# Output stores moved to the sync queue, the scalar engine's chunk loop flattened, and the last two row blocks finished together

A Trainium2 kernel in raw Bass, reviewed for correctness before it was run.

## The reference

~~~python
import numpy as np
import jax
import jax.numpy as jnp
def _softmax(x, axis=-1):
    return jax.nn.softmax(x, axis=axis)
def _gelu(x):
    return jax.nn.gelu(x, approximate=True)
def _silu(x):
    return jax.nn.silu(x)
def _sigmoid(x):
    return jax.nn.sigmoid(x)
def _layernorm(x, axis=-1, eps=1e-05):
    m = jnp.mean(x, axis=axis, keepdims=True)
    v = jnp.var(x, axis=axis, keepdims=True)
    return (x - m) / jnp.sqrt(v + eps)
def _scatter_add(tgt, idx, src, axis=0):
    return tgt.at[idx].add(src)
def _segment_sum(src, seg, n):
    return jax.ops.segment_sum(src, seg, n)
kernel_name = 'mk_adj_resnorm_d1_adj_r2_907d80'
def setup_inputs(seed: int=0):
    np.random.seed(seed)
    _w = jnp.asarray
    def _rec_inputs():
        import jax
        import jax.numpy as jnp
        _gk = jax.random.key(seed)
        x = -0.000929 + 1 * jax.random.normal(jax.random.fold_in(_gk, 1), (8192, 64), jnp.float32)
        _w = (1.0 + jnp.arange(8192, dtype=jnp.float32)) ** (-0.5)
        _w = _w / _w.mean()
        _pij = jnp.clip(0.000244141 * _w[:, None] * _w[None, :], 0.0, 1.0)
        _a = jax.random.uniform(jax.random.fold_in(_gk, 2), (8192, 8192)) < _pij
        _a = jnp.logical_or(_a, jnp.eye(8192, dtype=bool))
        _af = _a.astype(jnp.float32)
        _af = _af * jax.random.uniform(jax.random.fold_in(_gk, 3), (8192, 8192), jnp.float32, 0.05, 1)
        adj = _af
        return (x, adj)
    x, adj = _rec_inputs()
    def _L0_gnn_setup():
        import jax, jax.numpy as jnp
        import numpy as np
        P_DROP = 0.1
        key = jax.random.key(seed)
        k1, k2, k3 = jax.random.split(key, 3)
        N, D = (8192, 64)
        x = jax.random.normal(k1, (N, D), dtype=jnp.float32)
        adj = jax.random.uniform(k2, (N, N), dtype=jnp.float32)
        u = jax.random.uniform(k3, (N, D), dtype=jnp.float32)
        return {'x': x, 'adj': adj, 'u': u}
    _L0_gnn_all = _L0_gnn_setup()
    _L0_gnn_in = {k: v for k, v in _L0_gnn_all.items() if k in ('u',)}
    del _L0_gnn_all
    return {'x': x, 'adj': adj, 'L0_gnn_u': _L0_gnn_in['u']}
def reference(x, adj, L0_gnn_u):
    import jax
    import jax.numpy as jnp
    def _L0_gnn_ref(x, adj, u):
        import jax, jax.numpy as jnp
        import numpy as np
        P_DROP = 0.1
        keep = (u >= P_DROP).astype(x.dtype)
        x_drop = x * keep / (1.0 - P_DROP)
        return jnp.matmul(adj, x_drop)
    x = _layernorm(x + _L0_gnn_ref(x, adj, L0_gnn_u), axis=-1)
    return x
_drawn_inputs = setup_inputs
def setup_inputs(seed=0):
    import zlib
    import numpy as np
    out = dict(_drawn_inputs(seed))
    spreads = {}
    factors = {}
    for name, (base, spread) in spreads.items():
        noise = np.random.default_rng([zlib.crc32(name.encode()), seed]).standard_normal(out[name].shape)
        drawn = base * np.exp(spread * noise) if base else spread * noise
        out[name] = jnp.asarray(drawn.astype(out[name].dtype))
    for name, factor in factors.items():
        out[name] = (out[name] * factor).astype(out[name].dtype)
    return out
~~~

## The kernel before

This version passed the check below.

~~~python
import concourse.bass as bass
from concourse import mybir
from contextlib import ExitStack
N = 8192
D = 64
P = 128
NB = N // P
COLS = 512
CHUNKS = N // COLS
J = COLS // P
SLOTS = 2
PB = NB // SLOTS
NARROW = 2
LAST_J = J // NARROW
LAST_COLS = LAST_J * P
LAST_PB = PB * COLS // LAST_COLS
LAST_SLOTS = NB // LAST_PB
FINAL = CHUNKS - 2 + NARROW
GROUP = 4
RING = 5
HALF = PB // 2
ROWS = (CHUNKS - 1) * SLOTS
HALVES = NB // HALF
P_DROP = 0.1
KEEP = 1.0 - P_DROP
EPS = 1e-5
PARTS = ((26, 21, 17), (14, 11, 9, 8, 6, 5, 4, 3, 2, 2))
def graph_layernorm(nc, x, adj, adj_last, u, out):
    fp32 = mybir.dt.float32
    ALU = mybir.AluOpType
    ACT = mybir.ActivationFunctionType
    AX_X = mybir.AxisListType.X
    ctx = ExitStack()
    with ctx:
        def sb(name, shape):
            return ctx.enter_context(nc.sbuf_tensor(name, shape, fp32))
        def pb(name, shape):
            return ctx.enter_context(nc.psum_tensor(name, shape, fp32))
        def sem(name):
            return ctx.enter_context(nc.semaphore(name))
        ring = sb("ring", [P, RING * HALF, COLS])
        x_sb = sb("x_sb", [P, NB, D])
        xdrop = sb("xdrop", [P, NB, D])
        node_sum = sb("node_sum", [P, 2, NB])
        late_free = sb("late_free", [P, 1])
        fold = sb("fold", [P, D])
        lift = sb("lift", [P, P])
        eps = sb("eps", [P, 1])
        eps_lifted = sb("eps_lifted", [P, 1])
        sums_T = sb("sums_T", [P, COLS])
        y = sb("y", [P, J, D])
        squares = sb("squares", [P, J, D])
        square_sum = sb("square_sum", [P, J])
        std = sb("std", [P, J])
        rstd = sb("rstd", [P, J])
        acc = [pb(f"acc{i}", [P, COLS]) for i in range(2)]
        folded = pb("folded", [P, J, D])
        lifted = pb("lifted", [P, LAST_J, COLS])
        narrow = ring[:, :, :].rearrange("p b i -> p (b i)").rearrange("p (b i) -> p b i", i=LAST_COLS)
        parts = [(m, sum(sizes[:n]), size) for m, sizes in enumerate(PARTS) for n, size in enumerate(sizes)]
        row_in = [sem(f"row_in{w}") for w in range(RING)]
        wrap_in = sem("wrap_in")
        late_in = sem("late_in")
        part_in = [sem(f"part_in{n}") for n in range(len(parts))]
        x_in = sem("x_in")
        u_in = sem("u_in")
        half_used = sem("half_used")
        narrow_done = sem("narrow_done")
        sums_copied = sem("sums_copied")
        half_copied = sem("half_copied")
        folded_ready = sem("folded_ready")
        y_ready = sem("y_ready")
        dropped = sem("dropped")
        fold_zero = sem("fold_zero")
        fold_half = sem("fold_half")
        fold_ready = sem("fold_ready")
        lift_zero = sem("lift_zero")
        lift_ready = sem("lift_ready")
        eps_ready = sem("eps_ready")
        masked = sem("masked")
        node_sum_ready = sem("node_sum_ready")
        x_centred = sem("x_centred")
        squares_ready = sem("squares_ready")
        var_ready = sem("var_ready")
        last_var = [sem(f"last_var{j}") for j in range(LAST_J)]
        std_ready = sem("std_ready")
        rstd_ready = sem("rstd_ready")
        rows_ready = sem("rows_ready")
        stored = sem("stored")
        block = ctx.enter_context(nc.Block())
        @block.sync
        def _(sp):
            sp.dma_start(x_sb[:, :, :], x[:, :, :]).then_inc(x_in, 16)
            sp.dma_start(xdrop[:, :, :], u[:, :, :]).then_inc(u_in, 16)
            def load(r, w, first, halves, arrived):
                place = (2 * w + first) % RING
                sp.dma_start(ring[:, place * HALF:(place + halves) * HALF, :],
                             adj[r, :, first * HALF:(first + halves) * HALF, :]).then_inc(arrived, 16)
            def whole(r, w):
                load(r, w, 0, 2, row_in[w])
            def wrapped(r, w):
                sp.wait_ge(half_used, r * 2 - (RING - 1))
                load(r, w, 0, 1, row_in[w])
                sp.wait_ge(half_used, r * 2 - (RING - 2))
                load(r, w, 1, 1, wrap_in)
            WRAP = RING // 2
            whole(0, 0)
            whole(1, 1)
            load(2, WRAP, 0, 1, row_in[WRAP])
            sp.wait_ge(half_used, 1)
            load(2, WRAP, 1, 1, wrap_in)
            for w in range(WRAP + 1, RING):
                sp.wait_ge(half_used, w * 2 - (RING - 2))
                whole(w, w)
            with sp.Fori(1, ROWS // RING - 1) as t:
                for w in range(RING):
                    r = t * RING + w
                    if w == WRAP:
                        wrapped(r, w)
                    else:
                        sp.wait_ge(half_used, r * 2 - (RING - 2))
                        whole(r, w)
            for w in range(RING):
                r = ROWS - RING + w
                if w == WRAP:
                    wrapped(r, w)
                elif w < RING - 1:
                    sp.wait_ge(half_used, r * 2 - (RING - 2))
                    whole(r, w)
                else:
                    sp.wait_ge(half_used, r * 2 - (RING - 2))
                    load(r, w, 0, 1, row_in[w])
                    load(r, w, 1, 1, late_in)
            for n, (m, b, size) in enumerate(parts):
                end = (m * LAST_PB + b + size - 1) // (2 * HALF)
                sp.wait_ge(half_used, 2 * ROWS - (RING - 1) + end)
                sp.dma_start(narrow[:, m * LAST_PB + b:m * LAST_PB + b + size, :],
                             adj_last[m, :, b:b + size, :]).then_inc(part_in[n], 16)
            sp.wait_ge(rows_ready, FINAL + LAST_J)
            sp.dma_start(out[:, NB - LAST_J:NB, :], x_sb[:, NB - LAST_J:NB, :]).then_inc(stored, 16)
        @block.gpsimd
        def _(pool):
            nc.gpsimd.memset(late_free[:, :], 0.0).then_inc(late_in, (ROWS // RING - 1) * 16)
            nc.gpsimd.memset(eps[:, :], EPS).then_inc(eps_ready, 1)
            nc.gpsimd.memset(eps_lifted[:, :], EPS * KEEP * KEEP).then_inc(eps_ready, 1)
            nc.gpsimd.memset(fold[:, :], 0.0).then_inc(fold_zero, 1)
            pool.wait_ge(fold_zero, 1)
            nc.gpsimd.affine_select(out=fold[:, :], in_=fold[:, :], compare_op=ALU.not_equal, fill=1.0, base=0,
                                    pattern=[[-1, D]], channel_multiplier=1).then_inc(fold_half, 1)
            pool.wait_ge(fold_half, 1)
            nc.gpsimd.affine_select(out=fold[:, :], in_=fold[:, :], compare_op=ALU.not_equal, fill=1.0, base=-D,
                                    pattern=[[-1, D]], channel_multiplier=1).then_inc(fold_ready, 1)
            nc.gpsimd.memset(lift[:, :], 0.0).then_inc(lift_zero, 1)
            pool.wait_ge(lift_zero, 1)
            nc.gpsimd.affine_select(out=lift[:, :], in_=lift[:, :], compare_op=ALU.not_equal, fill=KEEP, base=0,
                                    pattern=[[-1, P]], channel_multiplier=1).then_inc(lift_ready, 1)
        @block.tensor
        def _(pe):
            def products(i, piece, k0, blocks, cols):
                for b in range(blocks):
                    k = k0 + b
                    h = k % 2
                    last = nc.tensor.matmul(acc[i][D * h:D * h + D, 0:cols], xdrop[:, k, :], piece[:, b, :],
                                            start=(k < 2), stop=(k >= NB - 2))
                return last
            def fold_rows(c, nj=J):
                pe.wait_ge(sums_copied, c + 1)
                for j in range(nj):
                    last = nc.tensor.matmul(folded[:, j, :], sums_T[:, j * P:j * P + P], fold[:, :],
                                            start=True, stop=True)
                last.then_inc(folded_ready, 1)
            pe.wait_ge(fold_ready, 1)
            with pe.Fori(0, (CHUNKS - 1) // RING) as f:
                for v in range(RING):
                    for n in range(HALVES):
                        h = v * HALVES + n
                        cycle = f * (HALVES // 2) + h // (2 * RING)
                        w = h % (2 * RING) // 2
                        if h % 2 == 0:
                            pe.wait_ge(row_in[w], cycle * 16 + 16)
                        elif w == RING // 2:
                            pe.wait_ge(wrap_in, cycle * 16 + 16)
                        elif w == RING - 1:
                            pe.wait_ge(late_in, cycle * 16 + 16)
                        if v == 0:
                            pe.wait_ge(dropped, n + 1)
                        place = h % RING
                        products(0, ring[:, place * HALF:(place + 1) * HALF, :], n * HALF, HALF,
                                 COLS).then_inc(half_used, 1)
                    fold_rows(f * RING + v)
            for m in range(NARROW):
                for n, (of, k0, size) in enumerate(parts):
                    if of != m:
                        continue
                    pe.wait_ge(part_in[n], 16)
                    b = m * LAST_PB + k0
                    last = products(1 - m, narrow[:, b:b + size, :], k0, size, LAST_COLS)
                    if k0 + size == NB:
                        last.then_inc(narrow_done, 1)
                    if m and k0 == 0:
                        fold_rows(CHUNKS - 1, nj=LAST_J)
                        pe.wait_ge(lift_ready, 1)
                        pe.wait_ge(x_centred, HALVES)
                        for j in range(LAST_J):
                            nc.tensor.matmul(lifted[:, j, 0:D], lift[:, :], x_sb[:, NB - LAST_J + j, :],
                                             start=True, stop=False)
            pe.wait_ge(sums_copied, FINAL + 1)
            nc.tensor.matmul(lifted[:, 0, 0:D], sums_T[:, 0:P], fold[:, :],
                             start=False, stop=True).then_inc(folded_ready, 1)
            pe.wait_ge(half_copied, 1)
            nc.tensor.matmul(lifted[:, 1, 0:D], sums_T[:, P:2 * P], fold[:, :],
                             start=False, stop=True).then_inc(folded_ready, 1)
        @block.scalar
        def _(act):
            act.wait_ge(eps_ready, 2)
            def spread(c, nj=J):
                act.wait_ge(var_ready, c + 1)
                nc.scalar.activation(std[:, 0:nj], square_sum[:, 0:nj], ACT.Sqrt, bias=eps[:, :],
                                     scale=1.0 / D).then_inc(std_ready, 1)
            def wide(c, again=True):
                act.wait_ge(half_used, c * HALVES + HALVES)
                if again:
                    act.wait_ge(folded_ready, c)
                nc.scalar.copy(sums_T[:, :], acc[0][:, :]).then_inc(sums_copied, 1)
                spread(c)
            def store(c, first, blocks):
                act.wait_ge(rows_ready, c + 1)
                act.dma_start(out[:, bass.ds(first, blocks), :], x_sb[:, bass.ds(first, blocks), :]).then_inc(stored, 16)
            wide(0, again=False)
            for c in range(1, GROUP):
                wide(c)
            store(3, 0, GROUP * J)
            with act.Fori(1, CHUNKS // GROUP - 1) as g:
                for n in range(GROUP):
                    wide(g * GROUP + n)
                store(g * GROUP + (GROUP - 1), g * (GROUP * J), GROUP * J)
            for n in range(GROUP - 1):
                wide(CHUNKS - GROUP + n)
            act.wait_ge(narrow_done, 1)
            act.wait_ge(folded_ready, CHUNKS - 1)
            nc.scalar.copy(sums_T[:, 0:LAST_COLS], acc[1][:, 0:LAST_COLS]).then_inc(sums_copied, 1)
            spread(CHUNKS - 1, LAST_J)
            store(CHUNKS - 1, NB - GROUP * J, GROUP * J - LAST_J)
            act.wait_ge(narrow_done, 2)
            act.wait_ge(folded_ready, FINAL)
            nc.scalar.copy(sums_T[:, 0:P], acc[0][:, 0:P]).then_inc(sums_copied, 1)
            nc.scalar.copy(sums_T[:, P:2 * P], acc[0][:, P:2 * P]).then_inc(half_copied, 1)
            for j in range(LAST_J):
                act.wait_ge(folded_ready, FINAL + 1 + j)
                nc.scalar.activation(squares[:, j, :], lifted[:, j, 0:D], ACT.Square,
                                     accum_out=square_sum[:, j:j + 1]).then_inc(last_var[j], 1)
            for j in range(LAST_J):
                act.wait_ge(last_var[j], 1)
                nc.scalar.activation(std[:, j:j + 1], square_sum[:, j:j + 1], ACT.Sqrt, bias=eps_lifted[:, :],
                                     scale=1.0 / D).then_inc(std_ready, 1)
            act.wait_ge(stored, 16 * (CHUNKS // GROUP + 1))
        @block.vector
        def _(dve):
            def quarter(q):
                return slice(q * HALF, q * HALF + HALF)
            def centre(out, in_, q, which, ready):
                n = which * HALVES + q + 1
                nc.vector.reduce_sum(node_sum[:, which, quarter(q)], in_[:, quarter(q), :],
                                     AX_X).then_inc(node_sum_ready, 1)
                dve.wait_ge(node_sum_ready, n)
                sums = node_sum[:, which, quarter(q)].unsqueeze(2).to_broadcast([P, HALF, D])
                nc.vector.scalar_tensor_tensor(out=out[:, quarter(q), :], in0=sums, scalar=-1.0 / D,
                                               in1=in_[:, quarter(q), :], op0=ALU.mult,
                                               op1=ALU.add).then_inc(ready, 1)
            dve.wait_ge(x_in, 16)
            dve.wait_ge(u_in, 16)
            for q in range(HALVES):
                nc.vector.scalar_tensor_tensor(out=xdrop[:, quarter(q), :], in0=xdrop[:, quarter(q), :], scalar=P_DROP,
                                               in1=x_sb[:, quarter(q), :], op0=ALU.is_ge,
                                               op1=ALU.mult).then_inc(masked, 1)
                dve.wait_ge(masked, q + 1)
                centre(xdrop, xdrop, q, 0, dropped)
            for q in range(HALVES):
                centre(x_sb, x_sb, q, 1, x_centred)
            dve.wait_ge(x_centred, HALVES)
            def per_row(v, nj):
                return v[:, 0:nj].unsqueeze(2).to_broadcast([P, nj, D])
            def normalise(c, block0, nj=J):
                dve.wait_ge(folded_ready, c + 1)
                nc.vector.scalar_tensor_tensor(out=y[:, 0:nj, :], in0=folded[:, 0:nj, :],
                                               scalar=1.0 / KEEP, in1=x_sb[:, bass.ds(block0, nj), :],
                                               op0=ALU.mult, op1=ALU.add).then_inc(y_ready, 1)
                dve.wait_ge(y_ready, c + 1)
                nc.vector.tensor_tensor(squares[:, 0:nj, :], y[:, 0:nj, :], y[:, 0:nj, :],
                                        ALU.mult).then_inc(squares_ready, 1)
                dve.wait_ge(squares_ready, c + 1)
                nc.vector.reduce_sum(square_sum[:, 0:nj], squares[:, 0:nj, :], AX_X).then_inc(var_ready, 1)
                dve.wait_ge(std_ready, c + 1)
                nc.vector.reciprocal(rstd[:, 0:nj], std[:, 0:nj]).then_inc(rstd_ready, 1)
                dve.wait_ge(rstd_ready, c + 1)
                nc.vector.tensor_tensor(x_sb[:, bass.ds(block0, nj), :], y[:, 0:nj, :], per_row(rstd, nj),
                                        ALU.mult).then_inc(rows_ready, 1)
                dve.wait_ge(rows_ready, c + 1)
            with dve.Fori(0, CHUNKS - 1) as c:
                normalise(c, c * J)
            normalise(CHUNKS - 1, NB - J, nj=LAST_J)
            for j in range(LAST_J):
                dve.wait_ge(std_ready, FINAL + 1 + j)
                nc.vector.reciprocal(rstd[:, j:j + 1], std[:, j:j + 1]).then_inc(rstd_ready, 1)
                dve.wait_ge(rstd_ready, FINAL + 1 + j)
                nc.vector.tensor_scalar_mul(x_sb[:, NB - LAST_J + j, :], lifted[:, j, 0:D],
                                            rstd[:, j:j + 1]).then_inc(rows_ready, 1)
def kernel(x, adj, L0_gnn_u):
    import numpy as np
    import concourse.bacc as bacc
    from concourse.bass_utils import run_bass_kernel_spmd
    nc = bacc.Bacc("TRN2", target_bir_lowering=False, num_devices=1)
    fp32 = mybir.dt.float32
    a = np.asarray(adj).reshape(P, CHUNKS, J, P, SLOTS, PB)[:, :CHUNKS - 1].transpose(1, 4, 3, 5, 2, 0)
    z = np.asarray(adj).reshape(P, CHUNKS, NARROW, LAST_J, P, LAST_SLOTS, LAST_PB)[:, -1].transpose(1, 4, 3, 5, 2, 0)
    arrays = {
        "x": np.ascontiguousarray(x).reshape(P, NB, D),
        "adj": np.ascontiguousarray(a).reshape((CHUNKS - 1) * SLOTS, P, PB, COLS),
        "adj_last": np.ascontiguousarray(z).reshape(SLOTS, P, LAST_PB, LAST_COLS),
        "u": np.ascontiguousarray(L0_gnn_u).reshape(P, NB, D),
    }
    args = [nc.dram_tensor(n, v.shape, fp32, kind="ExternalInput").ap() for n, v in arrays.items()]
    out = nc.dram_tensor("out", (P, NB, D), fp32, kind="ExternalOutput").ap()
    graph_layernorm(nc, *args, out)
    r = run_bass_kernel_spmd(nc, [arrays], core_ids=[0])
    return r.results[0]["out"].reshape(N, D)
~~~

## The change

The change takes the grouped output stores off the scalar engine. The sync engine instead issues one store of the first 62 row blocks and one of the last two, so the scalar engine's chunk loop becomes a plain loop over chunks 1 to 14. The final two blocks now share one square root, one reciprocal and one multiply, which shortens the instruction chain at the tail. The last narrow slab of the adjacency matrix is also cut into eight pieces instead of ten.

~~~diff
--- before.py
+++ after.py
@@ -15,17 +15,16 @@
 LAST_COLS = LAST_J * P
 LAST_PB = PB * COLS // LAST_COLS
 LAST_SLOTS = NB // LAST_PB
 FINAL = CHUNKS - 2 + NARROW
-GROUP = 4
 RING = 5
 HALF = PB // 2
 ROWS = (CHUNKS - 1) * SLOTS
 HALVES = NB // HALF
 P_DROP = 0.1
 KEEP = 1.0 - P_DROP
 EPS = 1e-5
-PARTS = ((26, 21, 17), (14, 11, 9, 8, 6, 5, 4, 3, 2, 2))
+PARTS = ((26, 21, 17), (15, 12, 10, 8, 7, 5, 4, 3))
 def graph_layernorm(nc, x, adj, adj_last, u, out):
     fp32 = mybir.dt.float32
     ALU = mybir.AluOpType
     ACT = mybir.ActivationFunctionType
@@ -81,9 +80,9 @@
         node_sum_ready = sem("node_sum_ready")
         x_centred = sem("x_centred")
         squares_ready = sem("squares_ready")
         var_ready = sem("var_ready")
-        last_var = [sem(f"last_var{j}") for j in range(LAST_J)]
+        last_var = sem("last_var")
         std_ready = sem("std_ready")
         rstd_ready = sem("rstd_ready")
         rows_ready = sem("rows_ready")
         stored = sem("stored")
@@ -135,10 +134,13 @@
                 end = (m * LAST_PB + b + size - 1) // (2 * HALF)
                 sp.wait_ge(half_used, 2 * ROWS - (RING - 1) + end)
                 sp.dma_start(narrow[:, m * LAST_PB + b:m * LAST_PB + b + size, :],
                              adj_last[m, :, b:b + size, :]).then_inc(part_in[n], 16)
-            sp.wait_ge(rows_ready, FINAL + LAST_J)
+            sp.wait_ge(rows_ready, FINAL)
+            sp.dma_start(out[:, 0:NB - LAST_J, :], x_sb[:, 0:NB - LAST_J, :]).then_inc(stored, 16)
+            sp.wait_ge(rows_ready, FINAL + 1)
             sp.dma_start(out[:, NB - LAST_J:NB, :], x_sb[:, NB - LAST_J:NB, :]).then_inc(stored, 16)
+            sp.wait_ge(stored, 32)
         @block.gpsimd
         def _(pool):
             nc.gpsimd.memset(late_free[:, :], 0.0).then_inc(late_in, (ROWS // RING - 1) * 16)
             nc.gpsimd.memset(eps[:, :], EPS).then_inc(eps_ready, 1)
@@ -222,39 +224,27 @@
                 if again:
                     act.wait_ge(folded_ready, c)
                 nc.scalar.copy(sums_T[:, :], acc[0][:, :]).then_inc(sums_copied, 1)
                 spread(c)
-            def store(c, first, blocks):
-                act.wait_ge(rows_ready, c + 1)
-                act.dma_start(out[:, bass.ds(first, blocks), :], x_sb[:, bass.ds(first, blocks), :]).then_inc(stored, 16)
             wide(0, again=False)
-            for c in range(1, GROUP):
+            with act.Fori(1, CHUNKS - 1) as c:
                 wide(c)
-            store(3, 0, GROUP * J)
-            with act.Fori(1, CHUNKS // GROUP - 1) as g:
-                for n in range(GROUP):
-                    wide(g * GROUP + n)
-                store(g * GROUP + (GROUP - 1), g * (GROUP * J), GROUP * J)
-            for n in range(GROUP - 1):
-                wide(CHUNKS - GROUP + n)
             act.wait_ge(narrow_done, 1)
             act.wait_ge(folded_ready, CHUNKS - 1)
             nc.scalar.copy(sums_T[:, 0:LAST_COLS], acc[1][:, 0:LAST_COLS]).then_inc(sums_copied, 1)
             spread(CHUNKS - 1, LAST_J)
-            store(CHUNKS - 1, NB - GROUP * J, GROUP * J - LAST_J)
             act.wait_ge(narrow_done, 2)
             act.wait_ge(folded_ready, FINAL)
             nc.scalar.copy(sums_T[:, 0:P], acc[0][:, 0:P]).then_inc(sums_copied, 1)
             nc.scalar.copy(sums_T[:, P:2 * P], acc[0][:, P:2 * P]).then_inc(half_copied, 1)
             for j in range(LAST_J):
                 act.wait_ge(folded_ready, FINAL + 1 + j)
                 nc.scalar.activation(squares[:, j, :], lifted[:, j, 0:D], ACT.Square,
-                                     accum_out=square_sum[:, j:j + 1]).then_inc(last_var[j], 1)
-            for j in range(LAST_J):
-                act.wait_ge(last_var[j], 1)
-                nc.scalar.activation(std[:, j:j + 1], square_sum[:, j:j + 1], ACT.Sqrt, bias=eps_lifted[:, :],
-                                     scale=1.0 / D).then_inc(std_ready, 1)
-            act.wait_ge(stored, 16 * (CHUNKS // GROUP + 1))
+                                     accum_out=square_sum[:, j:j + 1]).then_inc(last_var, 1)
+            act.wait_ge(rstd_ready, FINAL)
+            act.wait_ge(last_var, LAST_J)
+            nc.scalar.activation(std[:, 0:LAST_J], square_sum[:, 0:LAST_J], ACT.Sqrt, bias=eps_lifted[:, :],
+                                 scale=1.0 / D).then_inc(std_ready, 1)
         @block.vector
         def _(dve):
             def quarter(q):
                 return slice(q * HALF, q * HALF + HALF)
@@ -298,14 +288,13 @@
                 dve.wait_ge(rows_ready, c + 1)
             with dve.Fori(0, CHUNKS - 1) as c:
                 normalise(c, c * J)
             normalise(CHUNKS - 1, NB - J, nj=LAST_J)
-            for j in range(LAST_J):
-                dve.wait_ge(std_ready, FINAL + 1 + j)
-                nc.vector.reciprocal(rstd[:, j:j + 1], std[:, j:j + 1]).then_inc(rstd_ready, 1)
-                dve.wait_ge(rstd_ready, FINAL + 1 + j)
-                nc.vector.tensor_scalar_mul(x_sb[:, NB - LAST_J + j, :], lifted[:, j, 0:D],
-                                            rstd[:, j:j + 1]).then_inc(rows_ready, 1)
+            dve.wait_ge(std_ready, FINAL + 1)
+            nc.vector.reciprocal(rstd[:, 0:LAST_J], std[:, 0:LAST_J]).then_inc(rstd_ready, 1)
+            dve.wait_ge(rstd_ready, FINAL + 1)
+            nc.vector.tensor_tensor(x_sb[:, NB - LAST_J:NB, :], lifted[:, :, 0:D], per_row(rstd, LAST_J),
+                                    ALU.mult).then_inc(rows_ready, 1)
 def kernel(x, adj, L0_gnn_u):
     import numpy as np
     import concourse.bacc as bacc
     from concourse.bass_utils import run_bass_kernel_spmd
~~~

## The check

The check is the build for the chip, then a run in the instruction-level simulator with its race detector on. The run must end, and the outputs must be finite and agree with the reference within bounds. The ways it can end:

A. it passes
B. a data race: two accesses to the same memory (SBUF, PSUM or DRAM) that nothing orders, a PSUM bank conflict among them
C. a semaphore race: a wait that different increments can meet, or an increment or clear that is not ordered with a wait and can change what the wait sees
D. deadlock or hang: instructions wait on each other for ever, whether the build finds the cycle, the simulator stops, or the run times out
E. NaN or inf turns up in an output or on the way
F. wrong values: finite, but they differ from the reference by more than the check allows
G. a read of memory that was never written or still holds another tile's data, or an access out of bounds
H. the build refuses the kernel: no space, an operand or instruction that the hardware rules do not allow, or a check of the builder such as low-precision accumulation
I. the chip stops the program with an error

## The review, before the run

Constants used: CHUNKS=16, J=4, LAST_J=2, HALVES=4, ROWS=30, FINAL=16.

**Loop and counts.** `act.Fori(1, CHUNKS - 1)` runs c=1..14, since the other loops in the file show an exclusive end. With `wide(0)` that is 15 wide chunks, as before.
- `sums_copied`: 15 + 1 (chunk 15) + 1 (final) = 17. PE's last wait is `FINAL + 1` = 17.
- `std_ready`: 15 + 1 + 1 = 17. DVE waits for `FINAL + 1` = 17.
- `folded_ready`: 16 + 2 = 18. ACT waits for 17, then 18.
- `rstd_ready` and `rows_ready` reach 16 through `normalise`, then 17. SP waits for 16 and 17.
- `last_var`: two increments, waited at `LAST_J`.
- `stored`: two DMAs, 32. `sp.wait_ge(stored, 32)` needs both in full.

No wait in the code but SP's closing `sp.wait_ge(stored, 32)` depends on a store, so moving stores to SP closes no cycle.

**What the removed stores ordered.** The old `store(CHUNKS - 1, ...)` made ACT wait for `rows_ready` 16, so it held ACT behind all of `normalise(15)`. Each buffer that ACT writes afterwards needs another order.
- `std`: DVE's reciprocal for chunk 15 reads it and the joint Sqrt overwrites it. The new `act.wait_ge(rstd_ready, FINAL)` stands before the Sqrt and covers this.
- `squares`: DVE's reduction for chunk 15 ends with `var_ready` 16, which `spread(CHUNKS - 1, LAST_J)` waits for.
- `square_sum`: this deserves the least trust. ACT's Sqrt in `spread(15)` reads it, and the Square with `accum_out=square_sum[:, j:j + 1]` overwrites it before the `rstd_ready` wait. Order still exists. The Square waits for `folded_ready` 17, whose matmul waits for `sums_copied` 17. That increment comes from an ACT copy queued behind the reading Sqrt on the same in-order engine.
- `sums_T`: the copies still wait for `folded_ready` 16, after PE's last read of the old contents.
- `folded`: DVE's read precedes `var_ready` 16, hence precedes the final copies.

**Final DVE work.** `std_ready` 17 follows `last_var` 2, so both Squares have finished reading `lifted`. Both closing matmuls precede that through `folded_ready` 18, so no other engine is in either bank.
- `lifted[:, :, 0:D]` is a [128, 2, 64] read across two banks. The Trainium skill's page "Advanced Engine Details and Errata" says one instruction may read several PSUM banks.
- Only one input is in PSUM; `per_row(rstd, LAST_J)` is in SBUF and matches in shape.
- `rstd` is overwritten only after `normalise(15)` ends with `dve.wait_ge(rows_ready, c + 1)`. The new read-after-write waits for `rstd_ready` 17.

**Stores against writes of `x_sb`.** At `rows_ready` 16, blocks 0..61 are final. The first store reads 0:62 while DVE may write 62:64, which is disjoint. The second waits for 17. PE's `lift` reads of blocks 62 and 63 precede the closing matmuls in program order, so they precede DVE's overwrite.

**New PARTS.** 15+12+10+8+7+5+4+3 = 64, so `narrow_done` still fires at `k0 + size == NB`. Narrow blocks 64..127 lie in ring places 2 and 3, and SP waits for `half_used` 58 or 59. The last tenants are halves 57 and 58, so each place is free. A piece that crosses places takes the later `end`.

**Numerics.** The last blocks carry KEEP times the wanted row. `eps_lifted` is EPS·KEEP², so the scale cancels, and batching the two columns changes no arithmetic.

**Builder.** `act.wait_ge(folded_ready, c)` passes the bare loop value where other waits pass an expression. That should be the simpler case. Dropping `GROUP` leaves no use of it behind.

A 0.91, B 0.04, C 0.01, D 0.01, E 0.003, F 0.01, G 0.002, H 0.01, I 0.005

Forecast: A

## The result

The version passed the check. It also gave the right result on a Trainium2 chip.

## An earlier try

An earlier version of this change failed with a data race:

~~~text
RaceCondition: Single-core race (core 0)
WRITE(std) without proper synchronization with prior op READ(std) which is DVE instruction #99, but this WRITE is only synchronized with DVE instructions through #98.
Prior Instruction I-856 : DVE Reciprocal wait:S[std_ready]>=16 out=[dt.float32@rstd_set:[[4, 128], [1, 2]]] in=[dt.float32@std_set:[[4, 128], [1, 2]]]  update:S[rstd_ready]++1
Current Instruction I-783 : ACT Activation wait:S[last_var]>=2 out=[dt.float32@std_set:[[4, 128], [1, 2]]] in=[dt.float32@square_sum_set:[[4, 128], [1, 2]], dt.float32@eps_lifted_set:[[1, 128], [1, 1]], 0.015625, 0] func=ActivationFunctionType.Sqrt  update:S[std_ready]++1
~~~

From that version to this one:

~~~diff
--- before.py
+++ after.py
@@ -240,6 +240,7 @@
                 act.wait_ge(folded_ready, FINAL + 1 + j)
                 nc.scalar.activation(squares[:, j, :], lifted[:, j, 0:D], ACT.Square,
                                      accum_out=square_sum[:, j:j + 1]).then_inc(last_var, 1)
+            act.wait_ge(rstd_ready, FINAL)
             act.wait_ge(last_var, LAST_J)
             nc.scalar.activation(std[:, 0:LAST_J], square_sum[:, 0:LAST_J], ACT.Sqrt, bias=eps_lifted[:, :],
                                  scale=1.0 / D).then_inc(std_ready, 1)
~~~

## Why

The edit removes a wait along with a store. The old `store(CHUNKS - 1, NB - GROUP * J, GROUP * J - LAST_J)` made the scalar engine wait for `rows_ready` 16, so all of the vector engine's work on chunk 15 was done before the scalar engine began the tail. The question is what now orders each buffer that the tail writes again.

**`std`.** The chunk 15 reciprocal `nc.vector.reciprocal(rstd[:, 0:nj], std[:, 0:nj])` reads `std`, and the joint Sqrt overwrites it. Chunks 1 to 15 need no extra wait here. Their Sqrt in `spread` waits for `var_ready`, which a vector reduction raises after the previous chunk's reciprocal.

The joint Sqrt has no such link, because the scalar engine makes its own sums with `accum_out` and counts them in `last_var`. The earlier try shows the gap. Its Sqrt's own wait was `S[last_var]>=2`, and the detector found it "only synchronized with DVE instructions through #98", while the reciprocal is #99. The reduction that raises `var_ready` stands just before that reciprocal in the code, which fits those two numbers.

The one line added since then is `act.wait_ge(rstd_ready, FINAL)`. `rstd_ready` reaches 15 in the loop and 16 with chunk 15. Its 17th increment waits for `std_ready` 17, which this same Sqrt raises, so only chunk 15's reciprocal can complete the wait. Waiting for 15 instead would let the Sqrt go one reciprocal too early (not run).

**`square_sum`.** The chunk 15 Sqrt reads it and the Square with `accum_out=square_sum[:, j:j + 1]` overwrites it. The Square waits for `folded_ready` 17. That count comes from a matmul behind `pe.wait_ge(sums_copied, FINAL + 1)`, and the copy that raises `sums_copied` to 17 follows the Sqrt in the scalar engine's queue. The vector engine's write of the chunk 15 sums is covered by `var_ready` 16 in `spread(CHUNKS - 1, LAST_J)`.

**`lifted` and `rstd`.** The last vector block waits for `std_ready` 17, counted as 15 wide chunks, chunk 15 and the joint Sqrt. That Sqrt follows both Squares through `act.wait_ge(last_var, LAST_J)`, and the second Square follows both closing matmuls. No other engine is then in the two banks that `lifted[:, :, 0:D]` reads. Had the vector engine waited for `FINAL` here, chunk 15's own Sqrt would have met it and the reciprocal could have read the old `std` (not run).

**`x_sb` and the stores.** At `rows_ready` 16, blocks 0 to 61 are final. The first store reads `x_sb[:, 0:NB - LAST_J, :]` while the vector engine may write blocks 62 and 63, which are disjoint. The second store waits for `FINAL + 1`, the single increment of the joint multiply. Keeping the old `FINAL + LAST_J` would ask for 18 where only 17 arrive, and the sync engine would wait for ever (not run).

**The narrow pieces.** 15+12+10+8+7+5+4+3 is 64, so one piece still ends at `k0 + size == NB` and raises `narrow_done`. `part_in` is sized from the same list.

The result confirms these orders together. The earlier try isolates only the `std` wait. The other chains rest on the code and on the detector reporting nothing in the final version.

## On a chip

A simulator pass leaves open the real timing between instructions of one engine: the Trainium skill's page "VectorE: DVE Perf Modes" reports stale same-engine reads on trn2 where no semaphore stands between writer and reader. In the changed vector code `dve.wait_ge(rstd_ready, FINAL + 1)` covers that case, and the chip run shown gave the right result. Nothing shown says how many chip runs were made.

## The review in hindsight

The forecast was right. The deciding step was to ask "What the removed stores ordered" and then look for another order for each buffer the scalar engine writes afterwards. That led to `std` and to the line `act.wait_ge(rstd_ready, FINAL)`, which is the line whose absence made the earlier try race.

Two steps were thinner than they could be. On `std` the review counts `rstd_ready` to 16 through `normalise` and says the wait "covers this", but does not spell out that only chunk 15's reciprocal can bring the count to 16. It also does not say why earlier chunks need no such wait: `var_ready` comes from the vector engine there, while the last sums come from the scalar engine. The review gave "the least trust" to `square_sum`. It closed that doubt with a correct chain, but the earlier try shows that `std` was a buffer hanging on a single line.

## What to carry to other kernels

When a store or other instruction is removed, list every buffer its wait was also protecting and find another order for each, especially for overwrites after reads. When one round does a step on a different engine than the other rounds, as the last sum of squares is here the scalar engine's own, check whether the semaphore that ties the two engines together in the other rounds still does so. When several increments are merged into one, recount every wait on that semaphore and check that only the intended increment can meet it.
